# A change to a kernel

A Trainium2 kernel in raw Bass for eight cores. Each change is traced through the code before it is run; then its result is given, and at the end why.

## The inputs

From the reference program:

~~~python
kernel_name = 'mk_metaformer_d1_conv_nhwc384_1a5eb8'
_drawn_inputs = setup_inputs
def setup_inputs(seed: int = 0):
    np.random.seed(seed)
    _w = jnp.asarray
    def _rec_inputs():
        import jax
        import jax.numpy as jnp
        _gk = jax.random.key(seed)
        x = -0.0005963 + 1.001 * jax.random.normal(jax.random.fold_in(_gk, 1), (8, 32, 32, 384), jnp.float32)
        return x
    x = _rec_inputs()
    def _L0_conv_setup():
        import jax, jax.numpy as jnp
        import numpy as np
        B, H, W, DIM = (8, 32, 32, 384)
        HEAD_DIM = 32
        NUM_HEADS = DIM // HEAD_DIM
        ATTN_DIM = NUM_HEADS * HEAD_DIM
        GP_NUM = 20
        key = jax.random.key(seed)
        k1, k2, k3, k4 = jax.random.split(key, 4)
        x = jax.random.normal(k1, (B, H, W, DIM), dtype=jnp.float32)
        W_qkv = jax.random.normal(k2, (DIM, 3 * ATTN_DIM), dtype=jnp.float32) * DIM ** (-0.5)
        gp_w = jax.random.normal(k3, (GP_NUM, DIM), dtype=jnp.float32) * DIM ** (-0.5)
        t_param = jnp.ones((1,), dtype=jnp.float32)
        W_proj = jax.random.normal(k4, (ATTN_DIM, DIM), dtype=jnp.float32) * ATTN_DIM ** (-0.5)
        return {'x': x, 'W_qkv': W_qkv, 'gp_w': gp_w, 't_param': t_param, 'W_proj': W_proj}
    _L0_conv_all = _L0_conv_setup()
    _L0_conv_in = {k: v for k, v in _L0_conv_all.items() if k in ('W_qkv', 'gp_w', 't_param', 'W_proj', )}
    del _L0_conv_all
    def _L0_ffn_setup():
        import jax, jax.numpy as jnp
        import numpy as np
        D_MODEL = 384
        D_FF = 1536
        key = jax.random.key(seed)
        k_x, k1, k2, k3, k4 = jax.random.split(key, 5)
        std = 0.02
        return {'x': jax.random.normal(k_x, (16, 2048, D_MODEL), dtype=jnp.float32), 'c_fc_1': std * jax.random.normal(k1, (1536, 32), dtype=jnp.float32), 'c_fc_2': std * jax.random.normal(k2, (1, 12), dtype=jnp.float32), 'c_proj_1': std * jax.random.normal(k3, (32, 1536), dtype=jnp.float32), 'c_proj_2': std * jax.random.normal(k4, (12, 1), dtype=jnp.float32)}
    _L0_ffn_all = _L0_ffn_setup()
    _L0_ffn_in = {k: v for k, v in _L0_ffn_all.items() if k in ('c_fc_1', 'c_fc_2', 'c_proj_1', 'c_proj_2', )}
    del _L0_ffn_all
    return {
        "x": x,
        "L0_conv_W_qkv": _L0_conv_in["W_qkv"],
        "L0_conv_gp_w": _L0_conv_in["gp_w"],
        "L0_conv_t_param": _L0_conv_in["t_param"],
        "L0_conv_W_proj": _L0_conv_in["W_proj"],
        "L0_ffn_c_fc_1": _L0_ffn_in["c_fc_1"],
        "L0_ffn_c_fc_2": _L0_ffn_in["c_fc_2"],
        "L0_ffn_c_proj_1": _L0_ffn_in["c_proj_1"],
        "L0_ffn_c_proj_2": _L0_ffn_in["c_proj_2"],
    }
def setup_inputs(seed=0):
    import zlib
    import numpy as np
    out = dict(_drawn_inputs(seed))
    spreads = {}
    factors = {'L0_conv_gp_w': 8.0,
     'L0_ffn_c_fc_1': 8.0,
     'L0_ffn_c_fc_2': 8.0,
     'L0_ffn_c_proj_1': 8.0,
     'L0_ffn_c_proj_2': 8.0}
    for name, (base, spread) in spreads.items():
        noise = np.random.default_rng([zlib.crc32(name.encode()), seed]).standard_normal(out[name].shape)
        drawn = base * np.exp(spread * noise) if base else spread * noise
        out[name] = jnp.asarray(drawn.astype(out[name].dtype))
    for name, factor in factors.items():
        out[name] = (out[name] * factor).astype(out[name].dtype)
    return out
~~~

## The kernel

This version passes the check below. Parts that the changes do not touch are left out, as marked.

~~~python
from contextlib import ExitStack
import concourse.bass as bass
from concourse import mybir
F32 = mybir.dt.float32
F32R = mybir.dt.float32r
ALU = mybir.AluOpType
ACT = mybir.ActivationFunctionType
X = mybir.AxisListType.X
P = 128
CORES = 8
TOK, DIM = 1024, 384
HEAD_DIM, GP_NUM, FF = 32, 20, 1536
HEADS = DIM // HEAD_DIM
HG = P // HEAD_DIM
GROUPS = HEADS // HG
KC = DIM // P
TT = TOK // P
CH = 512
NC = TOK // CH
KRON = 32
KIN = DIM // KRON
FB = FF // P
NT = HG * TT
SCALE = float(HEAD_DIM) ** -0.5
SPLIT = 3 * HEAD_DIM
# ... lines 26 to 32 stand in the diff
PIECES = 4
PIECE = TOK // PIECES
S_BANK, ST_BANK, GG_BANK, AV_BANK, SIDE_BANK = 0, 2, 4, 6, 7
CHUNK = 2
CHUNKS = TT // CHUNK
CW = CHUNK * P
TILE_BANKS = (0, 2)
Z_BANK, H_BANKS, P_BANK = 4, (1, 5, 6, 7), 3
PAIRS, HIDDEN = FB // 2, 12
WIDE = DIM + KRON
BY_HAND = 2
DRAIN = TILES - LAG
FILL = LAG - 1
assert FILL % 3 == 0
LOGIT_BANKS = (SIDE_BANK, AV_BANK)
WARM = (12, 4, 6)
DIRECT = 2
QK0 = (("q", 0), ("k", 0), ("k", 1), ("q", 1))
def qk0_count(what, half):
    return QK0.index((what, half)) + 1
def qk0_bank(what, half):
    return 6 * half + (what == "k")
def xt_bank(t):
# ... lines 56 to 79 stand in the diff
PROJECT_AT, BACK_AT = (3, 5, 8), (11, 17, 23)
TURN_AT = {5: (2, 3), 10: (4,), 11: (5,), 16: (6,), 17: (7,)}
OUT_AT = {9: (0, 1, 2), 15: (3, 4, 5), 21: (6, 7, 8)}
STEPS = TILES + LAG + AV_LAG + 2
def s_bank(s):
    return (S_BANK, GG_BANK, ST_BANK)[s % 3] if s < FILL else S_BANK
def s_at(step):
    return [s for s in range(TILES) if (max(s - 2, 0) if s <= FILL else s - 1) == step]
def st_bank(j):
    return ST_BANK if j <= DRAIN else (ST_BANK, GG_BANK, S_BANK)[(j - 1 - DRAIN) % 3]
def gg_bank(j):
    return GG_BANK if j <= DRAIN else (GG_BANK, S_BANK, ST_BANK)[(j - DRAIN) % 3]
def side_turn(what, g, part):
    return [item[:3] for item in SIDE].index((what, g, part))
def shares():
    return [(g, t) for what, g, t, _ in SIDE if what == "proj"]
# ... lines 96 to 108 left out
def metaformer_layer(nc, x, w_qkv, w_proj, w_proj_last, gp_blocks, t_param, fc1, fc2, p1, p2_blocks, out):
    x_t = x.rearrange("(t p) c -> t p c", p=P)
    out_t = out.rearrange("(t p) c -> t p c", p=P)
    with ExitStack() as ctx:
        def sb(name, shape, dt=F32):
            return ctx.enter_context(nc.sbuf_tensor(name, shape, dt))
        def sem(name):
            return ctx.enter_context(nc.semaphore(name))
        wqkv = sb("wqkv", [P, GROUPS, 3, KC, P])
        wproj = sb("wproj", [P, KC, WIDE])
        gpb = sb("gpb", [P, GROUPS, HG * GP_NUM])
        fc1_s = sb("fc1_s", [P, FF], F32R)
        w_last = sb("w_last", [P, WIDE])
        f2_s = sb("f2_s", [P, KIN])
        p1_s = sb("p1_s", [P, FB, KRON])
# ... lines 124 to 131 left out
        xn_t = sb("xn_t", [P, KC, TOK])
        attn_t = sb("attn_t", [P, GROUPS, TOK])
# ... lines 134 to 136 left out
        ones = sb("ones", [P, (AUG - SPLIT) * HG * TOK // P])
# ... lines 138 to 140 left out
        q_src, kg_src = sb("q_src", [P, TOK]), sb("kg_src", [P, TOK])
        q_hi, q_lo = sb("q_hi", [P, TOK], F32R), sb("q_lo", [P, TOK], F32R)
        k_hi, k_lo = sb("k_hi", [P, TOK], F32R), sb("k_lo", [P, TOK], F32R)
        g_hi, g_lo = sb("g_hi", [P, TOK], F32R), sb("g_lo", [P, TOK], F32R)
        q_st = sb("q_st", [AUG, HG, TOK], F32R)
        k_st = sb("k_st", [AUG, HG, TOK], F32R)
        ga_st = sb("ga_st", [SPLIT, G_SLOTS, TOK], F32R)
        gb_st = sb("gb_st", [SPLIT, G_SLOTS, TOK], F32R)
        gw = sb("gw", [P, NT, HEAD_DIM])
        gmax, gsum, grec = sb("gmax", [P, NT]), sb("gsum", [P, NT]), sb("grec", [P, NT])
        v_s = sb("v_s", [P, 2, TOK])
        neg_s = sb("neg_s", [P, COPIES, TOK])
        neg_max, row_sum = sb("neg_max", [P, TILES]), sb("row_sum", [P, TILES])
        log_sum, neg_lse = sb("log_sum", [P, TILES]), sb("neg_lse", [P, TILES])
        lse_hi, lse_lo = sb("lse_hi", [TT, P], F32R), sb("lse_lo", [TT, P], F32R)
        attn = sb("attn", [P, RING, TOK])
        csum, crec = sb("csum", [P, TILES]), sb("crec", [P, TILES])
        vc = sb("vc", [P, VALUES, HEAD_DIM])
        o_s = sb("o_s", [P, 2, AV_W])
        attn_flat = attn[:, :, :].rearrange("p r n -> p (r n)")
# ... lines 161 to 167 stand in the diff
        w_thirds = w_work[:, KC * DIM + 6 * KC * KRON:KC * DIM + 9 * KC * KRON].rearrange("p (a i) -> p a i", i=3)
        w_pair = w_work[:, KC * DIM + 9 * KC * KRON:KC * DIM + 10 * KC * KRON]
        z4 = g_hi[:, :].rearrange("p (t r j) -> p t r j", r=P // KRON, j=KRON)
        x_work = wqkv[:, 0, :, :, :].rearrange("p w k n -> p (w k n)")
        x_blocks = x_work[:, 0:DIM].rearrange("p (j i) -> p j i", i=KIN)
        x_halves = x_work[:, DIM:DIM + 6 * KRON].rearrange("p (j i) -> p j i", i=6)
        x_thirds = x_work[:, DIM + 6 * KRON:DIM + 9 * KRON].rearrange("p (j i) -> p j i", i=3)
        x_pair = x_work[:, DIM + 9 * KRON:DIM + 10 * KRON]
        part_s = q_src[:, 0:2 * WIDE].rearrange("p (i c) -> p i c", c=WIDE)
        mlp_part = o_s
        ps = ctx.enter_context(nc.psum_tensor("ps", [P, 8, CH], F32))
        def wide(bank):
            return ps[:, bank:bank + NC, :].rearrange("p a n -> p (a n)")
        x_loaded = [sem(f"x_loaded{i}") for i in range(TT)]
        qk0_in, qkv_in, v_in, fc1_in = sem("qk0_in"), sem("qkv_in"), sem("v_in"), sem("fc1_in")
        gp_in, weights_in, t_in = sem("gp_in"), sem("weights_in"), sem("t_in")
# ... lines 184 to 190 stand in the diff
            sem("x_stat"), sem("x_var_ok"), sem("x_rstd_ok"), sem("xn_ok"), sem("xt_mm"), sem("xt_ok"))
        qk0_mm, qk0_hi, qk0_lo, q0_whole = sem("qk0_mm"), sem("qk0_hi"), sem("qk0_lo"), sem("q0_whole")
        logit0_mm, logit0_ok = sem("logit0_mm"), sem("logit0_ok")
        side_mm, side_free, alt_free = sem("side_mm"), sem("side_free"), sem("alt_free")
        split_hi, q_split, k_split, g_split = sem("split_hi"), sem("q_split"), sem("k_split"), sem("g_split")
        stacked = [sem(f"stacked{h}") for h in range(HG)]
        g_stacked = [sem(f"g_stacked{h}") for h in range(G_SLOTS)]
        g_exp, g_rec, g_ok = sem("g_exp"), sem("g_rec"), sem("g_ok")
        s_mm, s_max, s_exp, s_log, lse_ok, lse_hi_ok = (
            sem("s_mm"), sem("s_max"), sem("s_exp"), sem("s_log"), sem("lse_ok"), sem("lse_hi_ok"))
        lse_in = [sem(f"lse_in{h}") for h in range(HG)]
        st_mm, st_exp, gg_mm, a_ok = sem("st_mm"), sem("st_exp"), sem("gg_mm"), sem("a_ok")
        c_ok, vc_ok, av_mm, av_ev = sem("c_ok"), sem("vc_ok"), sem("av_mm"), sem("av_ev")
        attn_in = [sem("attn_in0"), sem("attn_in1")]
        part_ok = sem("part_ok")
        pj_mm, y_ok, y_stat, y_var_ok, y_rstd_ok = (
            sem("pj_mm"), sem("y_ok"), sem("y_stat"), sem("y_var_ok"), sem("y_rstd_ok"))
        z_hi_ok, z4_ok, z_mm, z_ok = sem("z_hi_ok"), sem("z4_ok"), sem("z_mm"), sem("z_ok")
        h_mm, h_ok, p_mm, p_ev, e_mm = sem("h_mm"), sem("h_ok"), sem("p_mm"), sem("p_ev"), sem("e_mm")
        out_ok = sem("out_ok")
        stored = sem("stored")
        dve_step, pool_step = sem("dve_step"), sem("pool_step")
# ... lines 213 to 219 left out
        def stacked_by(hd):
            g, h = divmod(hd, HG)
            return 6 * 16 * (g + 1) - (3 * 16 if h == 0 else 0)
        def turns_at(s):
            return [item[:3] for item in SIDE if item[3][-1] + 1 == s]
        block = ctx.enter_context(nc.Block())
        @block.sync
        def _(sp):
            for t in range(0, TT, 2):
                sp.dma_start(y[:, t, 0:DIM], x_t[t]).then_inc(x_loaded[t], 16)
            sp.wait_ge(const_ok, 2)
            sp.dma_start(k_st[SPLIT:AUG, :, :].bitcast(F32), ones[:, :]).then_inc(ones_ok, 16)
            for t in (TT - 2, TT - 1):
# ... lines 233 to 240 stand in the diff
                for r in places:
                    sp.dma_start(dst[HEAD_DIM * r:HEAD_DIM * (r + 1), slot, :].bitcast(F32),
                                 parts[r][rows, :].bitcast(F32)).then_inc(signal, 16)
            def rows_of(hd):
                return slice(HEAD_DIM * (hd % HG), HEAD_DIM * (hd % HG + 1))
            def stack_q(hd, places=range(3)):
                stack((q_hi, q_hi, q_lo), q_st, rows_of(hd), hd % HG, stacked[hd % HG], places)
            def stack_k(hd, places=range(3)):
                stack((k_hi, k_lo, k_hi), k_st, rows_of(hd), hd % HG, stacked[hd % HG], places)
            def restack_q(hd):
                sp.wait_ge(q_split, hd // HG)
                sp.wait_ge(st_mm, TT * (hd - HG + 1))
                stack_q(hd)
            def restack_k(hd):
                sp.wait_ge(k_split, hd // HG)
                stack_k(hd)
            def stack_g(hd):
                sp.wait_ge(g_split, hd // HG + 1)
                if hd >= G_SLOTS:
                    sp.wait_ge(gg_mm, TT * (hd - G_SLOTS + 1))
                stack((g_hi, g_hi, g_lo), ga_st, rows_of(hd), hd % G_SLOTS, g_stacked[hd % G_SLOTS])
                stack((g_hi, g_lo, g_hi), gb_st, rows_of(hd), hd % G_SLOTS, g_stacked[hd % G_SLOTS])
            def load_lse(hd):
                for r, part in enumerate((lse_hi, lse_lo)):
                    if r == 0:
                        sp.wait_ge(lse_hi_ok, hd + 1)
                    else:
                        wait_taken(sp, "lse", hd, 0)
                    sp.dma_start(q_st[SPLIT + r:SPLIT + r + 1, hd % HG, :].bitcast(F32).rearrange("o (t n) -> o t n", n=P),
                                 part[:, :].bitcast(F32)).then_inc(lse_in[hd % HG], 16)
            def load_attn(hd):
                sp.wait_ge(av_ev, hd + 1)
                for c in range(BY_HAND * P // AV_W if hd == HEADS - 1 else 0, AV_PARTS):
                    sp.dma_start(attn_t[rows_of(hd), hd // HG, c * AV_W:(c + 1) * AV_W],
                                 o_s[HEAD_DIM * c:HEAD_DIM * (c + 1), hd % 2, :]).then_inc(last_attn[c] if hd == HEADS - 1 else attn_in[hd % 2], 16)
            def load_last(_):
                sp.wait_ge(wide_ok, 1)
                for c in range(AV_PARTS):
                    sp.dma_start(w_last[HEAD_DIM * c:HEAD_DIM * (c + 1), DIM:WIDE],
                                 wproj[P - HEAD_DIM:P, KC - 1, DIM:WIDE]).then_inc(last_in, 16)
            def stack_first_q(half, signal):
                cols = slice(half * CH, (half + 1) * CH)
                sp.wait_ge(qk0_hi, qk0_count("q", half))
                for r, part in enumerate((q_hi, q_hi, q_lo)):
                    if part is q_lo:
                        sp.wait_ge(qk0_lo, qk0_count("q", half))
                    sp.dma_start(q_st[HEAD_DIM * r:HEAD_DIM * (r + 1), 0, cols].bitcast(F32),
# ... lines 288 to 291 left out
            stack_first_q(0, first_in)
            sp.wait_ge(qk0_hi, qk0_count("k", 1))
            stack((k_hi, k_lo, k_hi), k_st, rows_of(0), 0, first_in, (0, 2))
            sp.wait_ge(qk0_lo, qk0_count("k", 1))
            stack((k_hi, k_lo, k_hi), k_st, rows_of(0), 0, first_in, (1,))
            stack_first_q(1, stacked[0])
            for hd in (1, 2):
                stack_both(hd)
            jobs = []
            for hd in range(HEADS):
                g = hd // HG
                if g > 0:
                    passed = TT * (hd - HG) + TT + LAG
                    jobs.append((max(split_step("q", g, PIECES - 1) + 1, passed), restack_q, hd))
                    jobs.append((max(split_step("k", g, PIECES - 1) + 1, passed + 0.1), restack_k, hd))
                jobs.append((max(split_step("g", g, PIECES - 1) + (1.5 if g > 0 else 1.1),
# ... lines 308 to 314 stand in the diff
            def store(a, b):
                sp.dma_start(out_t[a:b].rearrange("t p c -> p t c"), y[:, a:b, 0:DIM]).then_inc(stored, 16)
            for c in range(CHUNKS - 1):
                sp.wait_ge(out_ok, CHUNK * (c + 1))
                store(CHUNK * c, CHUNK * (c + 1))
            for t in range(TT - CHUNK, TT):
                sp.wait_ge(out_ok, t + 1)
                store(t, t + 1)
            sp.wait_ge(stored, 16 * (CHUNKS - 1 + CHUNK))
        @block.gpsimd
        def _(pool):
            pool.memset(minus_half[:, :], -0.5).then_inc(pool_step, 1)
            pool.memset(eps1[:, :], 1e-6).then_inc(pool_step, 1)
# ... lines 328 to 332 left out
                               pattern=[[-1, P]], channel_multiplier=1).then_inc(ident_ok, 1)
            pool.memset(gw[:, :, :], 0.0).then_inc(const_ok, 1)
            pool.memset(ones[:, :], 1.0).then_inc(const_ok, 1)
            for t in range(TT):
                pool.wait_ge(x_stat, t + 1)
                pool.tensor_tensor(x_var[:, t:t + 1], x_stats_s[:, t, 7:8], eps1[:, :], ALU.add).then_inc(x_var_ok, 1)
                pool.wait_ge(x_var_ok, t + 1)
                pool.tensor_tensor(x_rstd[:, t:t + 1], x_var[:, t:t + 1], minus_half[:, :],
                                   ALU.pow).then_inc(x_rstd_ok, 1)
            pool.wait_ge(fc1_in, 16)
            pool.tensor_copy(fc1_s[:, :], fc1_raw).then_inc(fc1_ok, 1)
            pool.wait_ge(fc1_ok, 1)
            def rest_of_fc1(r):
# ... lines 346 to 354 stand in the diff
                pool.tensor_copy(hi[:, cols], whole[:, cols]).then_inc(split_hi, 1)
                splits[0] += 1
                pool.wait_ge(split_hi, splits[0])
                last = pool.tensor_tensor(lo[:, cols], whole[:, cols], hi[:, cols].bitcast(F32), ALU.subtract)
                if piece == PIECES - 1:
                    last.then_inc(done, 1)
            def split_piece(what, g, piece):
                if piece % 2 == 0:
                    wait_taken(pool, what, g, piece // 2)
                if piece == 0 and g > 0:
                    if what == "g":
                        for slot in range(G_SLOTS):
                            pool.wait_ge(g_stacked[slot], 6 * 16 * (HG // G_SLOTS) * g)
                    else:
                        for h in range(HG):
                            pool.wait_ge(stacked[h], stacked_by(HG * (g - 1) + h))
                if what == "q":
                    split(q_src, q_hi, q_lo, piece, q_split)
                elif what == "k":
                    split(kg_src, k_hi, k_lo, piece, k_split)
                else:
# ... lines 376 to 382 stand in the diff
                    return
                pool.wait_ge(w_part_step, n)
                m = wproj[:, :, DIM:WIDE]
                if n == 1:
                    pool.tensor_tensor(w_halves, w_rows[:, :, 0:6], w_rows[:, :, 6:12], ALU.add).then_inc(w_part_step, 1)
                elif n == 2:
                    pool.tensor_tensor(w_thirds, w_halves[:, :, 0:3], w_halves[:, :, 3:6], ALU.add).then_inc(w_part_step, 1)
                elif n == 3:
                    pool.tensor_tensor(w_pair, w_thirds[:, :, 0], w_thirds[:, :, 1], ALU.add).then_inc(w_part_step, 1)
                elif n == 4:
# ... lines 393 to 398 stand in the diff
                    pool.tensor_tensor(m, m, w_mean[:, :].unsqueeze(2).broadcast_to([P, KC, KRON]),
                                       ALU.subtract).then_inc(wide_ok, 1)
            def weigh_g(g, these):
                n = these.stop - these.start
                pool.tensor_tensor(gw[:, these, 0:GP_NUM], gw[:, these, 0:GP_NUM],
                                   grec[:, these].unsqueeze(2).broadcast_to([P, n, GP_NUM]), ALU.mult).then_inc(g_ok, 1)
            def x_part(t, n):
                if t == 0 and n == 0:
                    wait_taken(pool, "v", 0, 1)
                    pool.wait_ge(centred_ok, 2)
                if n > 0:
                    pool.wait_ge(x_part_step, (X_PART_STEPS - 1) * t + n)
                z = y[:, t, DIM:WIDE]
                if n == 0:
                    if t > 0:
                        pool.wait_ge(x_part_ok, t)
                    pool.tensor_tensor(x_blocks, y[:, t, 0:DIM].rearrange("p (j i) -> p j i", i=KIN),
                                       f2_s[:, :].unsqueeze(1).broadcast_to([P, KRON, KIN]), ALU.mult).then_inc(x_part_step, 1)
                elif n == 1:
                    pool.tensor_tensor(x_halves, x_blocks[:, :, 0:6], x_blocks[:, :, 6:12], ALU.add).then_inc(x_part_step, 1)
                elif n == 2:
                    pool.tensor_tensor(x_thirds, x_halves[:, :, 0:3], x_halves[:, :, 3:6], ALU.add).then_inc(x_part_step, 1)
                elif n == 3:
                    pool.tensor_tensor(x_pair, x_thirds[:, :, 0], x_thirds[:, :, 1], ALU.add).then_inc(x_part_step, 1)
                elif n == 4:
                    pool.tensor_tensor(z, x_pair, x_thirds[:, :, 2], ALU.add).then_inc(x_part_step, 1)
                elif n == 5:
                    pool.tensor_tensor(mean_part[:, t:t + 1], x_stats_s[:, t, 6:7], f2_sum[:, :],
# ... lines 427 to 432 stand in the diff
                    cols = slice(TT * hd, TT * (hd + 1))
                    pool.wait_ge(s_log, hd + 1)
                    pool.tensor_tensor(neg_lse[:, cols], neg_max[:, cols], log_sum[:, cols],
                                       ALU.subtract).then_inc(lse_ok, 1)
                j = s - LAG
                if 0 <= j < TILES:
                    hd, m = divmod(j, TT)
                    g, h = divmod(hd, HG)
                    pool.wait_ge(a_ok, j + 1)
                    pool.tensor_tensor(crec[:, j:j + 1], csum[:, j:j + 1], minus_one[:, :], ALU.pow).then_inc(c_ok, 1)
                    if j % NT == 0:
                        for part in range(NC):
                            wait_taken(pool, "v", g, part)
                    if j >= VALUES:
                        pool.wait_ge(av_mm, j - VALUES + 1)
                    pool.wait_ge(c_ok, j + 1)
                    first = m * P + h * HEAD_DIM
                    pool.tensor_tensor(vc[:, j % VALUES, :], v_s[:, g % 2, first:first + HEAD_DIM],
                                       crec[:, j:j + 1].broadcast_to([P, HEAD_DIM]), ALU.mult).then_inc(vc_ok, 1)
# ... lines 452 to 463 stand in the diff
                    if what == "proj":
                        wait_taken(pool, what, g, t)
                        pool.wait_ge(x_part_ok, t + 1)
                        if g == GROUPS - 1:
                            pool.wait_ge(part_ok, shares().index((0, t)) + 1)
                        pool.tensor_tensor(y[:, t, :], y[:, t, :], part_s[:, shares().index((g, t)) % 2, :],
                                           ALU.add).then_inc(part_ok, 1)
                for what, g, piece in splits_at(s):
                    split_piece(what, g, piece)
            for t in range(TT):
                pool.wait_ge(y_stat, t + 1)
                pool.tensor_tensor(y_var[:, t:t + 1], y_stats_s[:, t, 7:8], eps2[:, :], ALU.add).then_inc(y_var_ok, 1)
                pool.wait_ge(y_var_ok, t + 1)
                pool.tensor_tensor(y_rstd[:, t:t + 1], y_var[:, t:t + 1], minus_half[:, :], ALU.pow).then_inc(y_rstd_ok, 1)
        @block.scalar
        def _(act):
# ... lines 480 to 487 left out
            def take_x(t):
                act.wait_ge(xt_mm, t + 1)
# ... lines 490 to 520 left out
            def side(what, g, part):
                half = slice(part * CH, (part + 1) * CH)
                if what in ("logit", "lse"):
# ... lines 524 to 531 left out
                elif what == "k":
                    if part == 0:
                        act.wait_ge(g_split, g)
# ... lines 535 to 542 left out
                    act.copy(kg_src[:, half], side_ps).then_inc(done, 1)
                elif what == "proj":
                    n = shares().index((g, part))
                    if n == 0:
                        act.wait_ge(q_split, GROUPS - 1)
                        wait_taken(act, "logit", GROUPS - 1, 1)
                    if n >= 2:
                        act.wait_ge(part_ok, n - 1)
                    act.copy(part_s[:, n % 2, :], side_ps[:, 0:WIDE]).then_inc(done, 1)
            def log_sums(hd):
                cols = slice(TT * hd, TT * (hd + 1))
                act.wait_ge(s_exp, TT * (hd + 1))
                act.activation(log_sum[:, cols], row_sum[:, cols], ACT.Ln).then_inc(s_log, 1)
# ... lines 556 to 565 stand in the diff
            for s in range(STEPS):
                for turn in turns_at(s):
                    side(*turn)
                if s == TT:
                    log_sums(0)
                if s < TILES:
                    act.wait_ge(s_max, s + 1)
                    act.activation(neg_s[:, s % COPIES, :], neg_s[:, s % COPIES, :], ACT.Exp, bias=neg_max[:, s:s + 1],
                                   scale=-1.0, accum_out=row_sum[:, s:s + 1]).then_inc(s_exp, 1)
                done = s - LAG - AV_LAG + 1
                if done > 0 and done % TT == 0 and done <= TILES:
                    hd = done // TT - 1
                    act.wait_ge(av_mm, done)
# ... lines 579 to 581 left out
                if 0 <= s - LAG + 1 < TILES:
                    exp_products(s - LAG + 1)
                if s % TT == 0 and TT < s <= TILES:
                    log_sums(s // TT - 1)
                if s in GW_EXP:
                    g = GW_EXP.index(s)
                    if g == 0:
                        act.wait_ge(logit0_ok, NC)
                    else:
                        for part in range(NC):
                            wait_taken(act, "logit", g, part)
# ... lines 593 to 619 left out
        def _(pe):
            pe.wait_ge(ident_ok, 1)
            def transpose_x(t):
# ... lines 623 to 627 left out
                mm.then_inc(xt_mm, 1)
            def qk0(what, first):
                if what == "q" and first == 0:
                    pe.wait_ge(qk0_in, 16)
                pe.wait_ge(xt_ok, first + 2)
                tok, at = slice(first * P, (first + 2) * P), first * P % CH
                for k in range(KC):
                    mm = pe.matmul(ps[:, qk0_bank(what, first * P // CH), at:at + 2 * P], wqkv[:, 0, "qk".index(what), k, :],
# ... lines 636 to 682 left out
            def side(turn, what, g, part, piece, pieces):
# ... lines 684 to 689 left out
                if what in ("q", "k"):
# ... lines 691 to 693 left out
                    for i in range(2 * KC * piece // pieces, 2 * KC * (piece + 1) // pieces):
                        c, k = divmod(i, KC)
                        first = part * CH + c * w
                        mm = pe.matmul(side_ps[:, c * w:(c + 1) * w], wqkv[:, g, "qk".index(what), k, :], xn_t[:, k, first:first + w],
                                       start=(k == 0), stop=(k == KC - 1))
                elif what == "v":
                    if turn == side_turn("v", 0, 0) and piece == 0:
                        pe.wait_ge(v_in, 16)
                    for n in range(4 * KC * piece // pieces, 4 * KC * (piece + 1) // pieces):
# ... lines 703 to 706 left out
                                       start=(k == 0), stop=(k == KC - 1))
                elif what == "logit":
                    if part == 0:
                        wait_taken(pe, "q", g, 1)
                    mm = logits(g, part, SIDE_BANK)
                elif what == "g":
                    if part == 0:
                        pe.wait_ge(g_ok, g + 1 if g == 0 else g + 2)
                    elif g == 0:
                        pe.wait_ge(g_ok, 2)
                    for i in range(4):
                        t = 4 * part + i
                        mm = pe.transpose(side_ps[:, i * P:(i + 1) * P],
# ... lines 720 to 726 stand in the diff
                    i, n = divmod(piece, len(share_of(g)))
                    k, cols = share_of(g)[n], slice(WIDE // 2 * i, WIDE // 2 * (i + 1))
                    mm = pe.matmul(side_ps[:, cols], attn_t[:, k, part * P:(part + 1) * P], wproj[:, k, cols],
                                   start=(n == 0), stop=(k == share_of(g)[-1]))
                else:
                    pe.wait_ge(lse_ok, g + 1)
                    mm = pe.transpose(side_ps[0:TT, 0:P], neg_lse[:, TT * g:TT * (g + 1)], ident[:, :])
                if piece == pieces - 1:
                    mm.then_inc(side_mm, 1)
            def scores(s):
                hd, t = divmod(s, TT)
                g, h = divmod(hd, HG)
                if s < DIRECT:
                    return
                if s == DIRECT:
                    pe.wait_ge(first_in, 6 * 16)
                if t == 0 or s == TT // NC:
                    pe.wait_ge(stacked[h], stacked_by(hd))
                if s > FILL:
                    pe.wait_ge(s_max, s)
                elif s >= 3:
                    pe.wait_ge(s_max, s - 2)
                for c in range(NC):
                    mm = pe.matmul(ps[:, s_bank(s) + c, :], q_st[0:SPLIT, h, t * P:(t + 1) * P],
                                   k_st[0:SPLIT, h, c * CH:(c + 1) * CH], start=True, stop=True)
                mm.then_inc(s_mm, 1)
# ... lines 753 to 768 left out
            def group_weights(j):
# ... lines 770 to 777 left out
                elif j == DRAIN + 1:
                    pe.wait_ge(s_max, TILES)
# ... lines 780 to 785 left out
            def project_early(t):
                rows = slice(0, P - HEAD_DIM)
                if t == 0:
                    for n in range(2):
                        pe.wait_ge(attn_in[n], 16 * AV_PARTS * (HEADS // 2 - n))
                    pe.wait_ge(st_exp, TILES)
                else:
                    pe.wait_ge(a_ok, TILES - 1)
                pe.matmul(ps[:, TILE_BANKS[t], 0:WIDE], attn_t[rows, KC - 1, t * P:(t + 1) * P], wproj[rows, KC - 1, :],
                          start=True, stop=False)
            def weigh_values(j):
                hd, m = divmod(j, TT)
                if j == TILES - 1:
                    for t in range(BY_HAND):
                        project_early(t)
                if j == 0:
                    pe.wait_ge(alt_free, FILL_TURNS // 2)
                elif m == 0:
                    pe.wait_ge(av_ev, hd)
                pe.wait_ge(vc_ok, j + 1)
                for c in range(AV_PARTS):
                    mm = pe.matmul(ps[HEAD_DIM * c:HEAD_DIM * (c + 1), AV_BANK, 0:AV_W], vc[:, j % VALUES, :],
                                   attn[:, j % RING, c * AV_W:(c + 1) * AV_W], start=(m == 0), stop=(m == TT - 1))
                mm.then_inc(av_mm, 1)
            for s in range(STEPS):
# ... lines 811 to 822 stand in the diff
                            side(turn, what, g, part, piece, len(at))
                if s == 0:
                    pe.wait_ge(q0_whole, NC)
                    logits(0, 1, LOGIT_BANKS[1]).then_inc(logit0_mm, 1)
            def project(t):
                if t >= len(TILE_BANKS):
                    pe.wait_ge(y_ok, t - len(TILE_BANKS) + 1)
                here, tok = ps[:, TILE_BANKS[t % len(TILE_BANKS)], 0:WIDE], slice(t * P, (t + 1) * P)
                alone = (1, t) in shares()
                if not alone:
                    pe.matmul(here, attn_t[:, 1, tok], wproj[:, 1, :], start=True, stop=False)
                pe.wait_ge(last_attn[t * P // AV_W], 16)
                pe.matmul(here, attn_t[:, KC - 1, tok], wproj[:, KC - 1, :], start=alone, stop=True).then_inc(pj_mm, 1)
            def project_last(t):
# ... lines 837 to 841 left out
                pe.matmul(ps[:, TILE_BANKS[t % len(TILE_BANKS)], 0:WIDE], o_s[rows, (HEADS - 1) % 2, i:i + P], w_last[rows, :],
# ... lines 843 to 861 left out
            def mlp_out(r):
# ... lines 863 to 866 left out
                for i in range(4):
                    pair, half = 2 * r + i // 2, i % 2
                    mm = pe.matmul(ps[KRON * i:KRON * (i + 1), P_BANK, 0:CW], p1_s[:, 4 * n + i, :],
# ... lines 870 to 888 left out
            pe.wait_ge(fc1_ok, 3)
# ... lines 890 to 904 left out
        def _(dve):
            steps = [0]
            def mark(ins):
                steps[0] += 1
                ins.then_inc(dve_step, 1)
            def settle():
                dve.wait_ge(dve_step, steps[0])
# ... lines 912 to 947 left out
                logits = ps[:, bank, 0:w * GP_NUM].rearrange("p (a m) -> p a m", m=GP_NUM)
                step(dve.tensor_reduce(gmax[:, these], logits, X, ALU.max))
                dve.tensor_tensor(gw[:, these, 0:GP_NUM], logits,
                                  gmax[:, these].unsqueeze(2).broadcast_to([P, w, GP_NUM]),
                                  ALU.subtract).then_inc(taken, 1)
            def take_logits0(part):
                dve.wait_ge(logit0_mm, part + 1)
                take_logits(part, LOGIT_BANKS[part], logit0_ok)
            for n in range(len(QK0) - 1):
                rest_of_qk0(n)
            dve.wait_ge(t_act, 1)
            dve.scalar_tensor_tensor(tpar[:, 4:5], tpar[:, 0:1], 0.0, tpar[:, 3:4], ALU.max, ALU.add).then_inc(t_dve, 1)
            dve.wait_ge(t_dve, 2)
# ... lines 961 to 967 stand in the diff
            dve.tensor_reduce(w_sum[:, :], wproj[:, :, 0:DIM], X, ALU.add).then_inc(centred_ok, 1)
            dve.wait_ge(const_ok, 1)
            take_logits0(0)
            dve.wait_ge(g_exp, 1)
            sum_g(slice(0, NT // 2))
            rest_of_qk0(len(QK0) - 1)
            def side(what, g, part):
                turn = side_turn(what, g, part)
                side_ps, done = ps[:, side_bank(turn), :], freed(turn)
                if what == "logit":
                    wait_turn(dve, what, g, part)
                    take_logits(part, side_bank(turn), done)
                elif what == "lse":
# ... lines 981 to 987 left out
            for s in range(STEPS):
                j = s - LAG
                if s < TILES:
# ... lines 991 to 999 left out
                if 0 <= j < TILES:
                    a = attn[:, j % RING, :]
# ... lines 1002 to 1005 left out
                if s in GW_SUM:
                    g = GW_SUM.index(s)
# ... lines 1008 to 1037 left out
def kernel(x, L0_conv_W_qkv, L0_conv_gp_w, L0_conv_t_param, L0_conv_W_proj,
# ... lines 1039 to 1052 left out
    arrays = {
        "w_qkv": np.ascontiguousarray(
            np.asarray(L0_conv_W_qkv).reshape(KC, P, 3, GROUPS, P).transpose(1, 3, 2, 0, 4)),
        "w_proj": rows(L0_conv_W_proj),
        "w_proj_last": np.ascontiguousarray(np.tile(np.asarray(L0_conv_W_proj)[DIM - HEAD_DIM:], (AV_PARTS, 1))),
# ... lines 1058 to 1060 left out
        "fc2": np.ascontiguousarray(np.broadcast_to(np.asarray(L0_ffn_c_fc_2).reshape(1, KIN), (P, KIN))),
        "p1": np.ascontiguousarray(np.asarray(L0_ffn_c_proj_1).reshape(KRON, FB, P).transpose(2, 1, 0)),
        "p2_blocks": p2_blocks.reshape(P, DIM),
    }
    tokens = np.asarray(x).reshape(CORES, TOK, DIM)
    in_maps = [{"x": np.ascontiguousarray(tokens[c]), **arrays} for c in range(CORES)]
    nc = bacc.Bacc("TRN2", target_bir_lowering=False, num_devices=CORES)
    args = [nc.dram_tensor(name, a.shape, mybir.dt.from_np(a.dtype), kind="ExternalInput").ap()
            for name, a in in_maps[0].items()]
    args.append(nc.dram_tensor("out", (TOK, DIM), F32, kind="ExternalOutput").ap())
# ... lines 1071 to 1073 left out
~~~

## The check

Each version is built for the chip and then run in the instruction-level simulator with its race detector on. The run must end, and the outputs must be finite and agree with the reference within bounds. A version can fail by a data race, a semaphore race, a deadlock, NaN or inf, wrong values, a read of memory that it has not written, or a refusal by the build. The simulator fills memory that was never written with NaN and refuses most reads of bytes that still belong to an earlier tile.

## Change 1, to the kernel above

~~~diff
--- before.py
+++ after.py
@@ -26,7 +26,8 @@
 AUG = SPLIT + 2
 TILES = HEADS * TT
 LAG = 13
-AV_LAG = 3
+AV_LAG = 2
+AV_RUN = 2
 RING, COPIES, VALUES, G_SLOTS = 6, 3, 4, 2
 AV_PARTS = P // HEAD_DIM
 AV_W = TOK // AV_PARTS
@@ -56,24 +57,28 @@
     return t if t < 6 else t - 4
 def over(first, steps, pieces=6):
     return tuple(first + i * steps // pieces for i in range(pieces))
+def every_other(first, steps, pieces=6):
+    return tuple(first + 2 * (i * steps // pieces) for i in range(pieces))
+def scores_first(s):
+    return LAG < s <= TILES and s % 2 == 0
 SIDE = [
     ("v", 0, 0, over(0, 3)), ("g", 0, 0, (3,)), ("v", 0, 1, over(3, 2)), ("g", 0, 1, (5,)),
-    ("q", 1, 0, over(5, 3)), ("lse", 0, 0, (8,)), ("q", 1, 1, over(8, 6)), ("logit", 1, 0, (15,)), ("lse", 1, 0, (17,)),
-    ("logit", 1, 1, (18,)), ("k", 1, 0, over(19, 3)), ("k", 1, 1, over(22, 3)), ("lse", 2, 0, (25,)),
-    ("v", 1, 0, over(26, 4)), ("g", 1, 0, (30,)), ("g", 1, 1, (32,)), ("lse", 3, 0, (33,)),
-    ("v", 1, 1, over(34, 4)), ("q", 2, 0, over(38, 3)), ("lse", 4, 0, (41,)),
-    ("q", 2, 1, over(42, 4)), ("k", 2, 0, over(46, 3)), ("lse", 5, 0, (49,)),
-    ("k", 2, 1, over(50, 4)), ("logit", 2, 0, (54,)), ("logit", 2, 1, (56,)), ("lse", 6, 0, (57,)),
-    ("v", 2, 0, over(58, 6)), ("g", 2, 0, (64,)), ("lse", 7, 0, (65,)), ("g", 2, 1, (66,)),
-    ("v", 2, 1, over(67, 6)), ("lse", 8, 0, (73,)),
-    ("proj", 0, 0, (74, 75)), ("proj", 0, 1, (76, 77)), ("proj", 0, 2, (78, 79)), ("lse", 9, 0, (81,)),
-    ("proj", 0, 3, (82, 83)), ("proj", 1, 4, over(84, 2, 4)), ("proj", 1, 5, over(86, 3, 4)), ("lse", 10, 0, (89,)),
-    ("proj", 1, 6, over(90, 3, 4)), ("proj", 1, 7, over(93, 3, 4)), ("lse", 11, 0, (97,)),
-    ("proj", 2, 0, (99, 100)), ("proj", 2, 1, (101, 102)),
+    ("q", 1, 0, over(5, 3)), ("lse", 0, 0, (8,)), ("q", 1, 1, over(8, 5)), ("logit", 1, 0, (14,)), ("logit", 1, 1, (16,)),
+    ("lse", 1, 0, (17,)), ("k", 1, 0, every_other(18, 2)), ("k", 1, 1, every_other(22, 2)), ("lse", 2, 0, (25,)),
+    ("v", 1, 0, every_other(26, 3)), ("g", 1, 0, (32,)), ("lse", 3, 0, (33,)), ("g", 1, 1, (34,)),
+    ("v", 1, 1, every_other(36, 3)), ("lse", 4, 0, (41,)), ("q", 2, 0, every_other(42, 2)),
+    ("q", 2, 1, every_other(46, 2)), ("lse", 5, 0, (49,)), ("k", 2, 0, every_other(50, 2)),
+    ("k", 2, 1, every_other(54, 2)), ("lse", 6, 0, (57,)), ("logit", 2, 0, (58,)), ("logit", 2, 1, (60,)),
+    ("v", 2, 0, every_other(62, 2)), ("lse", 7, 0, (65,)), ("g", 2, 0, (66,)), ("g", 2, 1, (68,)),
+    ("v", 2, 1, every_other(70, 2)), ("lse", 8, 0, (73,)),
+    ("proj", 0, 0, (74, 74)), ("proj", 0, 1, (76, 76)), ("proj", 0, 2, (78, 78)), ("proj", 0, 3, (80, 80)), ("lse", 9, 0, (81,)),
+    ("proj", 1, 4, (82, 82, 84, 84)), ("proj", 1, 5, (86, 86, 88, 88)), ("lse", 10, 0, (89,)),
+    ("proj", 1, 6, (90, 90, 92, 92)), ("proj", 1, 7, (94, 94, 96, 96)), ("lse", 11, 0, (97,)),
+    ("proj", 2, 0, (100, 100)), ("proj", 2, 1, (104, 104)),
 ]
-W_PART_AT, W_PART_STEPS = 6, 7
+W_PART_STEPS, FC1_AT = 7, 9
 X_PART_AT, X_PART_STEPS = 18, 7
-GW_EXP, GW_SUM, GW_NORM = (1, 20, 58), (2, 21, 59), (3, 22, 60)
+GW_EXP, GW_SUM, GW_NORM = (1, 18, 62), (2, 19, 63), (3, 20, 64)
 FILL_TURNS = 6
 SPLIT_FROM = {("q", 2): 48, ("k", 2): 52}
 TAKE_Z, TAKE_MLP = (4, 9, 15), (8, 14, 20)
@@ -161,7 +166,7 @@
         xn = attn_flat[:, 0:TT * DIM].rearrange("p (t c) -> p t c", c=DIM)
         fc1_raw = attn_flat[:, TT * DIM:TT * DIM + FF]
         hidden_s = attn_flat[:, 0:HIDDEN * CH].rearrange("p (f n) -> p f n", n=CH)
-        w_work = attn_flat[:, 3 * TOK:RING * TOK]
+        w_work = attn_flat[:, 0:3 * TOK]
         w_blocks = w_work[:, 0:KC * DIM].rearrange("p (k j i) -> p k j i", k=KC, i=KIN)
         w_rows = w_work[:, 0:KC * DIM].rearrange("p (a i) -> p a i", i=KIN)
         w_halves = w_work[:, KC * DIM:KC * DIM + 6 * KC * KRON].rearrange("p (a i) -> p a i", i=6)
@@ -184,7 +189,7 @@
         last_attn = [sem(f"last_attn{c}") for c in range(AV_PARTS)]
         last_in, centred_ok, x_part_ok, x_part_step = (
             sem("last_in"), sem("centred_ok"), sem("x_part_ok"), sem("x_part_step"))
-        first_in, w_part_step, wide_ok = sem("first_in"), sem("w_part_step"), sem("wide_ok")
+        first_in, wproj_in, w_part_step, wide_ok = sem("first_in"), sem("wproj_in"), sem("w_part_step"), sem("wide_ok")
         ident_ok, const_ok, ones_ok = sem("ident_ok"), sem("const_ok"), sem("ones_ok")
         t_neg, t_exp, t_act, t_dve, fc1_ok = sem("t_neg"), sem("t_exp"), sem("t_act"), sem("t_dve"), sem("fc1_ok")
         x_stat, x_var_ok, x_rstd_ok, xn_ok, xt_mm, xt_ok = (
@@ -233,8 +238,10 @@
                 sp.wait_ge(x_loaded[t], 16)
             sp.dma_start(wqkv[:, 0, 2, :, :], w_qkv[:, 0, 2, :, :]).then_inc(v_in, 16)
             sp.dma_start(fc1_raw, fc1).then_inc(fc1_in, 16)
+            sp.dma_start(f2_s[:, :], fc2).then_inc(wproj_in, 16)
+            sp.dma_start(wproj[:, :, 0:DIM], w_proj).then_inc(wproj_in, 16)
             sp.dma_start(wqkv[:, 1:GROUPS, :, :, :], w_qkv[:, 1:GROUPS, :, :, :]).then_inc(qkv_in, 16)
-            for dst, src in ((f2_s[:, :], fc2), (wproj[:, :, 0:DIM], w_proj), (w_last[:, 0:DIM], w_proj_last), (p1_s[:, :, :], p1),
+            for dst, src in ((w_last[:, 0:DIM], w_proj_last), (p1_s[:, :, :], p1),
                              (p2_s[:, :], p2_blocks)):
                 sp.dma_start(dst, src).then_inc(weights_in, 16)
             def stack(parts, dst, rows, slot, signal, places=range(3)):
@@ -308,7 +315,7 @@
                                   TT * (hd - G_SLOTS) + TT + LAG + 0.5), stack_g, hd))
                 jobs.append((SIDE[side_turn("lse", hd, 0)][3][0] + 1.2, load_lse, hd))
                 jobs.append((TT * hd + TT + LAG + AV_LAG + 0.7, load_attn, hd))
-            jobs.append((W_PART_AT + W_PART_STEPS + 1.3, load_last, 0))
+            jobs.append((LAG + 0.4, load_last, 0))
             jobs.append((LAG + 0.2, stack_both, HG - 1))
             for _, job, hd in sorted(jobs, key=lambda j: j[0]):
                 job(hd)
@@ -346,9 +353,6 @@
                 rows_r = slice(KRON * r, KRON * (r + 1))
                 pool.tensor_tensor(fc1_s[rows_r, :], attn_flat[rows_r, TT * DIM:TT * DIM + FF],
                                    fc1_s[rows_r, :].bitcast(F32), ALU.subtract).then_inc(fc1_ok, 1)
-            rest_of_fc1(1)
-            rest_of_fc1(3)
-            pool.wait_ge(fc1_ok, 3)
             splits = [0]
             def split(whole, hi, lo, piece, done):
                 cols = slice(piece * PIECE, (piece + 1) * PIECE)
@@ -376,7 +380,8 @@
                     split(kg_src, g_hi, g_lo, piece, g_split)
             def w_part(n):
                 if n == 0:
-                    pool.wait_ge(centred_ok, 3)
+                    pool.wait_ge(wproj_in, 16 * 2)
+                    pool.wait_ge(xt_mm, TT)
                     pool.tensor_tensor(w_blocks, wproj[:, :, 0:DIM].rearrange("p k (j i) -> p k j i", i=KIN),
                                        f2_s[:, :].unsqueeze(1).unsqueeze(1).broadcast_to([P, KC, KRON, KIN]),
                                        ALU.mult).then_inc(w_part_step, 1)
@@ -393,6 +398,7 @@
                     pool.tensor_tensor(m, w_pair.rearrange("p (k j) -> p k j", k=KC),
                                        w_thirds[:, :, 2].rearrange("p (k j) -> p k j", k=KC), ALU.add).then_inc(w_part_step, 1)
                 elif n == 5:
+                    pool.wait_ge(centred_ok, 3)
                     pool.tensor_tensor(w_mean[:, :], w_sum[:, :], f2_mean[:, :].broadcast_to([P, KC]),
                                        ALU.mult).then_inc(w_part_step, 1)
                 else:
@@ -427,6 +433,8 @@
                                        ALU.mult).then_inc(x_part_step, 1)
                 else:
                     pool.tensor_tensor(z, z, mean_part[:, t:t + 1].broadcast_to([P, KRON]), ALU.subtract).then_inc(x_part_ok, 1)
+            for n in range(W_PART_STEPS):
+                w_part(n)
             for s in range(STEPS):
                 if s % TT == 0 and 0 < s <= TILES:
                     hd = s // TT - 1
@@ -452,12 +460,17 @@
                 if s == 0:
                     pool.wait_ge(g_rec, 1)
                     weigh_g(0, slice(0, NT // 2))
+                    pool.wait_ge(g_ok, 1)
+                    rest_of_fc1(1)
+                    pool.wait_ge(fc1_ok, 2)
+                if s == FC1_AT:
+                    pool.wait_ge(g_split, 1)
+                    rest_of_fc1(3)
+                    pool.wait_ge(fc1_ok, 3)
                 if s in GW_NORM:
                     g = GW_NORM.index(s)
                     pool.wait_ge(g_rec, g + 2)
                     weigh_g(g, slice(NT // 2 if g == 0 else 0, NT))
-                if 0 <= s - W_PART_AT < W_PART_STEPS:
-                    w_part(s - W_PART_AT)
                 if 0 <= s - X_PART_AT < TT * X_PART_STEPS:
                     x_part(*divmod(s - X_PART_AT, X_PART_STEPS))
                 for what, g, t in turns_at(s):
@@ -556,10 +569,10 @@
             def exp_products(j):
                 act.wait_ge(st_mm, j + 1)
                 if j == 0:
-                    act.wait_ge(fc1_ok, 3)
+                    act.wait_ge(wide_ok, 1)
                     act.wait_ge(xt_mm, TT)
                 if j == 3:
-                    act.wait_ge(wide_ok, 1)
+                    act.wait_ge(fc1_ok, 3)
                 if j >= RING:
                     act.wait_ge(av_mm, j - RING + 1)
                 act.activation(attn[:, j % RING, :], wide(st_bank(j)), ACT.Exp).then_inc(st_exp, 1)
@@ -720,7 +733,7 @@
                                           gw[:, HG * t:HG * (t + 1), :].rearrange("p h m -> p (h m)"), ident[:, :])
                 elif what == "proj":
                     if piece == 0:
-                        pe.wait_ge(weights_in, 16 * 5)
+                        pe.wait_ge(weights_in, 16 * 3)
                         for n in range(2):
                             pe.wait_ge(attn_in[n], 16 * AV_PARTS * HG // 2 * (share_of(g)[-1] + 1))
                         pe.wait_ge(wide_ok, 1)
@@ -811,12 +824,17 @@
                 j = s - LAG
                 if 0 <= j < TILES:
                     group_weights(j)
-                if 0 <= j - AV_LAG < TILES:
-                    weigh_values(j - AV_LAG)
+                if scores_first(s):
+                    for tile in s_at(s):
+                        scores(tile)
                 if 0 <= j + 1 < TILES:
                     transposed(j + 1)
-                for tile in s_at(s):
-                    scores(tile)
+                if not scores_first(s):
+                    for tile in s_at(s):
+                        scores(tile)
+                if j % AV_RUN == 0 and AV_RUN <= j <= TILES:
+                    for tile in range(j - AV_RUN, j):
+                        weigh_values(tile)
                 for turn, (what, g, part, at) in enumerate(SIDE):
                     for piece, its_step in enumerate(at):
                         if its_step == s:
@@ -961,7 +979,7 @@
             dve.tensor_scalar(tpar[:, 5:6], tpar[:, 4:5], SCALE, None, ALU.mult).then_inc(t_dve, 1)
             dve.wait_ge(t_dve, 3)
             dve.reciprocal(tpar[:, 6:7], tpar[:, 5:6]).then_inc(t_dve, 1)
-            dve.wait_ge(weights_in, 16 * 5)
+            dve.wait_ge(wproj_in, 16 * 2)
             dve.tensor_reduce(f2_sum[:, :], f2_s[:, :], X, ALU.add).then_inc(centred_ok, 1)
             dve.wait_ge(centred_ok, 1)
             dve.tensor_scalar(f2_mean[:, :], f2_sum[:, :], 1.0 / DIM, None, ALU.mult).then_inc(centred_ok, 1)
~~~

### Trace

1. Hunks in order.
 - Constants: `AV_LAG` 3 to 2, new `AV_RUN = 2`; `STEPS` becomes 96+13+2+2 = 113.
 - `SIDE` is rescheduled with `every_other`. `scores_first` is new, `W_PART_AT` is replaced by `FC1_AT = 9`, and the `GW_*` steps move.
 - `w_work` moves from columns 3072..6143 of `attn_flat` to 0..3071.
 - New semaphore `wproj_in`. Two DMAs leave `weights_in`, so its target drops from 5 to 3.
 - `load_last` job time becomes 13.4.
 - Pool: the fc1 remainders move into the loop, and all `w_part` calls move before it.
 - ACT: the `wide_ok` and `fc1_ok` waits in `exp_products` swap.
 - PE: value products run in pairs; scores go first on even steps.
 - DVE: waits `wproj_in` instead of `weights_in`.

2. `w_work` now lies on `xn` (`0:TT*DIM` = 0..3071) instead of `fc1_raw` (3072..4607). Its use is 1152 + 10*96 = 2112 columns, inside 3072. Could the Pool overwrite `xn` before the transposes read it? `w_part(0)` has `pool.wait_ge(xt_mm, TT)`, and each transpose tile ends with `mm.then_inc(xt_mm, 1)`. The Trainium skill's TensorE page says matmuls complete in program order, so 8 means all tiles are read. The writers of `xn` come before those reads. Closed.

3. Ring reuse: `exp_products(0)` writes slot 0 after `wide_ok >= 1`. That increment comes from `w_part(6)`, after waits on `w_part_step` 1..6, so all scratch reads in slots 0..2 are finished. `exp_products(3)` writes 3072 onward after `fc1_ok >= 3`. The counts are copy 1, remainder of row group 1 gives 2, remainder of row group 3 gives 3, with a Pool wait on 2 in between. Slots 4 and 5 follow later on ACT. The swap matches the new layout.

4. Loads: `wproj_in` has two DMAs of 16, and both readers wait for 32, the full total, so no partial count can satisfy it. `w_part(0)` reads `f2_s` and `wproj[:, :, 0:DIM]` after it; DVE does the same. `w_part(5)` reads `w_sum` and `f2_mean` after `centred_ok >= 3` (f2_sum 1, f2_mean 2, w_sum 3). The write to `wproj[:, :, DIM:WIDE]` is disjoint from DVE's read of `0:DIM`. PE side `proj` waits `weights_in` 48 = 3*16, which covers `w_last`, `p1_s`, `p2_s`, and `wide_ok`, which follows the Pool's wait for `wproj`. Closed.

5. Startup cycle? Pool stops in `w_part(5)` for DVE's w_sum. Before that DVE runs `rest_of_qk0` and the t chain, which follow qk0, ACT and constants. The Pool's x statistics and fc1 copy are already issued. DVE's later `take_logits0` and `sum_g` feed `g_rec` only after that. PE needs no `w_part` result to finish the transposes. SP issues both wproj DMAs before its stack waits. No cycle appears in the printed lines.

6. fc1 remainder at Pool step 9: `pool.wait_ge(g_split, 1)` waits on a Pool increment, raised by group 0's piece 3. Is that piece issued at step 8 or before? `split_step` is in lines left out. The g turns are at PE steps 3 and 5, so ACT takes them at 4 and 6; two pieces per half from there would end near step 7 or 8. Four pieces starting only at 6 would end at 9, after the wait, and would hang. The printed lines do not settle it, but they show no conflict. ACT needs `fc1_ok` 3 at step 15, long after Pool step 9.

7. Value products: a run happens at j even, 2..96, for tiles j-2 and j-1.
 - First: j=2, s=15, tiles 0 and 1. `alt_free` 3 comes from fill turns up to lse 0 at step 8. `vc_ok` 2 comes from Pool step 14.
 - Middle: j=8, s=21, tiles 6 and 7; `av_mm` reaches 8. ACT computes `done = s-13-2+1` = 8 at s=22, evacuates, and raises `av_ev` 1. Tile 8 runs at j=10, s=23, and waits `av_ev` 1. Since 8 is even, no pair straddles heads.
 - Last: j=96, s=109, tiles 94 and 95; ACT's done = 96 at s=110, below 113.
 - Rings: vc of tile 6 needs `av_mm` 3, and tile 2 ran at j=4. `exp_products(j+1)` needs tile j-5, already run. No wait points forward.

8. `project_early` is issued before tile 95 at s=109. Bank 0 last holds st of tile 95 ((95-84)%3 = 2, S_BANK), covered by `st_exp` 96. Bank 2 last holds gg of tile 94 ((94-83)%3 = 2, ST_BANK), covered by `a_ok` 95. Head 10 is evacuated at s=102, so the attn_in targets are reachable.

9. Scores before transposes, even s from 14 to 96: tile s+1 waits `s_max` s+1, raised in DVE's step s from scores issued at step s-1. That does not need the transpose that now follows. S_BANK is alone for s >= 12, and `transposed(84)` at step 96 uses ST_BANK with no scores left. Banks stay apart.

10. Schedule walk: entries stay chronological (14, 16, 17, 18/20, 22/24, 25, ... 96, 97, 100, 104), and the first six turns are unchanged, so bank alternation holds. logit 1 ends at 16, is taken at 17, and `GW_EXP` is 18; norm at 20 precedes g at 32. logit 2 ends at 60, is taken at 61, exp at 62, norm at 64, g at 66. v 2 is taken at 73 before vc of tile 64 at s=77. proj 1 needs head 7, evacuated at s=78, before PE step 82. Piece counts 2 and 4 for `proj` keep the old counts.

11. k 2 with `SPLIT_FROM` 52: its second half ends at PE step 56 and ACT takes it at 57. If Pool asked for it at 54, would a ring form? PE at 55 runs tiles 40 and 41, whose vc is issued by Pool step 54, before the splits. At 56 (j=43) no value product runs, so PE reaches the side piece. ACT reaches 57 needing `av_mm` 39 only. Pool stalls and resumes; SP's restack jobs lag but feed scores only at step 63.

12. Forecast: a pass is likely. The riskiest new access is `w_blocks` over `xn`, closed by `pool.wait_ge(xt_mm, TT)` and by `act.wait_ge(wide_ok, 1)` on reuse. The remaining risk is a hang at the step 9 `g_split` wait, through unseen split steps.

Verdict before the run: it passes the check (chance of passing: 82 in 100).

### Result

The version passed the check. It also gave the right result on a Trainium2 chip.

## Why change 1 passed

A near version failed with a data race:

~~~text
RaceCondition: Serialization hazard (Pool instruction with Q7 core 2 reading SBUF partitions 32-47 then Pool instruction with Q7 core 0 reading SBUF partitions 32-47): the earlier instruction is Pool instruction #38 and engine Pool is only synchronized with Pool instructions through #36 when the current instruction issues; two Q7 cores both reading, or both writing, the same 16 SBUF partitions at the same time can corrupt data and hang the Pool engine (seen on trn2 hardware). Make the Pool engine wait for the earlier instruction's completion before it issues the current one.
Earlier instruction:
[cut]
~~~

From that version to this one:

~~~diff
--- before.py
+++ after.py
@@ -77,5 +77,5 @@
     ("proj", 2, 0, (100, 100)), ("proj", 2, 1, (104, 104)),
 ]
-W_PART_STEPS, FC1_AT = 7, 10
+W_PART_STEPS, FC1_AT = 7, 9
 X_PART_AT, X_PART_STEPS = 18, 7
 GW_EXP, GW_SUM, GW_NORM = (1, 18, 62), (2, 19, 63), (3, 20, 64)
@@ -461,7 +461,11 @@
                     pool.wait_ge(g_rec, 1)
                     weigh_g(0, slice(0, NT // 2))
+                    pool.wait_ge(g_ok, 1)
                     rest_of_fc1(1)
+                    pool.wait_ge(fc1_ok, 2)
                 if s == FC1_AT:
+                    pool.wait_ge(g_split, 1)
                     rest_of_fc1(3)
+                    pool.wait_ge(fc1_ok, 3)
                 if s in GW_NORM:
                     g = GW_NORM.index(s)
~~~

The easiest place to break is the Pool hunk that moves `rest_of_fc1` into the loop. The rule comes from the message: two Q7 cores must not both read the same 16 partitions at once, so a Pool wait on completion is needed. `rest_of_fc1(1)` uses `rows_r` 32 to 63, so its core 0 reads partitions 32-47. The operands of `weigh_g` span 128 partitions, so core 2 reads 32-47.

The near version had no Pool wait on completion between them. In the printed Pool code only `rest_of_fc1(1)` has operands that start at partition 32, so it is the later instruction of the message. The last Pool completion waited for before it is that of `w_part(5)`, through the wait of `w_part(6)` on `w_part_step` 6. That fits the message's numbers: `w_part(5)` is #36, `w_part(6)` #37 and `weigh_g` #38. The passing version puts `pool.wait_ge(g_ok, 1)` between the pair, then `pool.wait_ge(fc1_ok, 2)` before later full-width work. At `FC1_AT`, `g_split` and `fc1_ok` 3 fence `rest_of_fc1(3)` (rows 96 to 127) likewise. The same diff moves `FC1_AT` from 10 to 9, which does not touch the reported pair, and no run shown here drops only the second fence.

Before the change, `pool.wait_ge(fc1_ok, 1)` ahead of both remainders and `pool.wait_ge(fc1_ok, 3)` behind them gave this order. The GPSIMD page agrees that consecutive Pool instructions are no barrier between cores.

The trace in hindsight. The forecast was right, but the trace never asked which Q7 cores share partitions, so the hazard the near version hit went unexamined. Step 3 listed the Pool wait on `fc1_ok` 2 only as counting, and step 6 weighed `g_split` only as a possible hang. What decided the forecast was the ordering of `w_work` over `xn` in steps 2 and 3. One statement of step 11 is false: ACT does not reach step 57 needing `av_mm` 39 only, since at step 54 `done` is 54-13-2+1 = 40 and `act.wait_ge(av_mm, done)` waits for 40. Its conclusion stands, because PE runs tiles 38 and 39 at step 53 (j=40). Step 6 rested on left-out lines for `split_step`; the pass settles its doubt, since the Pool did get past step 9. Step 11 was also conditional on unseen split steps, and the run ended without a hang.

To carry over. When a Pool instruction on a partition slice that does not start at 0 moves next to full-width Pool work, count its Q7 cores from its start partition and check for a Pool wait on completion both before and after it.
